# A change to a kernel

A Trainium2 kernel in raw Bass. Each change is traced through the code before it is run; then its result is given, and at the end why.

## The inputs

From the reference program:

~~~python
kernel_name = 'mk_sandwich_d1_jaxref_r4_d1c13b'
_drawn_inputs = setup_inputs
def setup_inputs(seed: int=0):
    np.random.seed(seed)
    _w = jnp.asarray
    def _L0_attn_setup():
        import jax, jax.numpy as jnp
        import numpy as np
        EMBED_DIM = 512
        NUM_HEADS = 16
        HEAD_DIM = EMBED_DIM // NUM_HEADS
        WINDOW = 128
        THETA = 10000.0
        def _rope_cos_sin(seq_len, dim, dtype):
            inv_freq = 1.0 / THETA ** (jnp.arange(0, dim, 2, dtype=jnp.float32) / dim)
            t = jnp.arange(seq_len, dtype=jnp.float32)
            angles = t[:, None] * inv_freq[None, :]
            angles = jnp.repeat(angles, 2, axis=-1)
            return (jnp.cos(angles).astype(dtype), jnp.sin(angles).astype(dtype))
        def _rotate_half(x):
            x2 = x.reshape(*x.shape[:-1], x.shape[-1] // 2, 2)
            rot = jnp.stack([-x2[..., 1], x2[..., 0]], axis=-1)
            return rot.reshape(x.shape)
        key = jax.random.key(seed)
        k1, k2, k3, k4 = jax.random.split(key, 4)
        x = jax.random.normal(k1, (2, 512, EMBED_DIM), dtype=jnp.float32)
        scale = 1.0 / np.sqrt(EMBED_DIM)
        W_qkv = jax.random.normal(k2, (EMBED_DIM, 3 * EMBED_DIM), dtype=jnp.float32) * scale
        W_out = jax.random.normal(k3, (EMBED_DIM, EMBED_DIM), dtype=jnp.float32) * scale
        b_out = jax.random.normal(k4, (EMBED_DIM,), dtype=jnp.float32) * 0.01
        return {'x': x, 'W_qkv': W_qkv, 'W_out': W_out, 'b_out': b_out}
    _L0_attn_in = _L0_attn_setup()
    def _L0_ffn_setup():
        import jax, jax.numpy as jnp
        import numpy as np
        D_MODEL = 512
        D_EXPERT = 2048
        EPS = 1e-08
        def ternary_quant(w):
            scale = jnp.mean(jnp.abs(w)) + EPS
            q = jnp.clip(jnp.round(w / scale), -1.0, 1.0) * scale
            return w + jax.lax.stop_gradient(q - w)
        key = jax.random.key(seed)
        k_x, k_up, k_gate, k_down = jax.random.split(key, 4)
        std_in = 1.0 / np.sqrt(D_MODEL)
        std_exp = 1.0 / np.sqrt(D_EXPERT)
        return {'x': jax.random.normal(k_x, (4, 512, D_MODEL), dtype=jnp.float32), 'W_up': jax.random.normal(k_up, (D_EXPERT, D_MODEL), dtype=jnp.float32) * std_in, 'W_gate': jax.random.normal(k_gate, (D_EXPERT, D_MODEL), dtype=jnp.float32) * std_in, 'W_down': jax.random.normal(k_down, (D_MODEL, D_EXPERT), dtype=jnp.float32) * std_exp}
    _L0_ffn_in = _L0_ffn_setup()
    _d = {'L0_attn_x': _L0_attn_in['x'], 'L0_attn_W_qkv': _L0_attn_in['W_qkv'], 'L0_attn_W_out': _L0_attn_in['W_out'], 'L0_attn_b_out': _L0_attn_in['b_out'], 'L0_ffn_W_up': _L0_ffn_in['W_up'], 'L0_ffn_W_gate': _L0_ffn_in['W_gate'], 'L0_ffn_W_down': _L0_ffn_in['W_down']}
    _x0 = _d['L0_attn_x']
    _d['L0_attn_x'] = jax.random.normal(jax.random.fold_in(jax.random.key(seed), 1), (2, 2048, 512), dtype=_x0.dtype)
    del _x0
    return _d
def setup_inputs(seed=0):
    import zlib
    import numpy as np
    out = dict(_drawn_inputs(seed))
    spreads = {}
    factors = {}
    for name, (base, spread) in spreads.items():
        noise = np.random.default_rng([zlib.crc32(name.encode()), seed]).standard_normal(out[name].shape)
        drawn = base * np.exp(spread * noise) if base else spread * noise
        out[name] = jnp.asarray(drawn.astype(out[name].dtype))
    for name, factor in factors.items():
        out[name] = (out[name] * factor).astype(out[name].dtype)
    return out
~~~

## The kernel

This version passes the check below. Parts that the changes do not touch are left out, as marked.

~~~python
from contextlib import ExitStack
import numpy as np
import concourse.bass as bass
from concourse import mybir
P = 128
F32 = mybir.dt.float32
F16 = mybir.dt.float16
F8 = mybir.dt.float8e4
I32 = mybir.dt.int32
ALU = mybir.AluOpType
ACT = mybir.ActivationFunctionType
AX = mybir.AxisListType
D = 512
H = 16
HD = D // H
WINDOW = P
F = 2048
BATCH, SEQ = 2, 2048
TOK = BATCH * SEQ
MT = 512
NM = TOK // MT
TT = MT // P
DC = D // P
FC = F // P
NG = H // 4
STEPS = TT * 2
UNITS = NG * STEPS
ALL_UNITS = NM * UNITS
VALUES = 2 * HD + 1
PER_BATCH = SEQ // MT
EPS = 1e-5
QKV_SCALE = 32.0
P_SCALE = 2.0 ** 14
XN_SCALE = 2.0 ** 10
H_SCALE = 2.0 ** -3
NEG = -1.0e38
LAG = 3
LEAD = 2
PARTS, TURNED = 2, 4
HT = 2
HALVES = 2 * NM
PAIRS = FC // 2
ALL_PAIRS = HALVES * PAIRS
HELD = 3
ACTIVE = 3
KEPT = TT + 1
WIDE = 2
DOWN_LAG = 2
FF_FIRST = 58
BY_PE = FF_FIRST
TAIL = ALL_UNITS + LAG + 2
END = FF_FIRST + 2 * (ALL_PAIRS + DOWN_LAG) + 8
CHUNK = 512
CHUNKS = D * F // P // CHUNK
PIECE = 2 * CHUNK
PIECES = D * F // P // PIECE
SUM_AT = [-1, -1, -1, -1, -1, -1, 2, 3,
          14, 17, 22, 23, 24, 25, 27, 28,
          33, 36, 38, 40, 45, 47, 49, 50]
LOAD_AT = [-1, -1, -1, -1, -1, -1, -1, -1,
           5, 7, 9, 11, 13, 15, 16, 18,
           28, 30, 35, 37, 41, 43, 45, 47]
UP_CUTS = [6, 6, 7, 7, 8, 8, 8, 9, 9, 9, 11, 14, 16, 17, 18, 19]
UP_SIGNS = [8, 9, 10, 11, 13, 16, 21, 22]
X_STATS = [8, 9, 11, 13]
IN_HEAD = 6
HOME = [8, 9, 3, 2, 1, 4, 0, 5,
        6, 7, 8, 9, 3, 2, 1, 4,
        0, 5, 6, 7, 3, 2, 1, 4]
EARLY = 56
LOW_FIRST = (22, 23, 52)
FEWER_PROBS = 60
T_BY_DMA, OT_BY_DMA = 3, 1
U16 = mybir.dt.uint16
WARM_UP = [14, 0, 4, 2, 3, 12]
ROUNDER = 1.5 * 2.0 ** 23
FILLER = [
    [("Q", 2, (0, 1))],
    [("Q", 2, (2, 3))],
    [("K", 2, (0, 1))],
    [("K", 2, (2, 3))],
    [("V", 1, (0, 1))],
    [("V", 1, (2, 3)), ("OT", 3, ())],
    [("Y", 0, (0, 1))],
    [("Y", 0, (2, 3))],
    [("Y", 1, (0, 1))],
    [("Y", 1, (2, 3))],
    [("V", 2, (0, 1))],
    [("V", 2, (2, 3))],
    [("Q", 3, (0, 1))],
    [("Q", 3, (2, 3)), ("K", 3, (0,))],
    [("K", 3, (1, 2))],
    [("K", 3, (3,)), ("Y", 2, (0,))],
    [("Y", 2, (1, 2))],
    [("Y", 2, (3,)), ("V", 3, (0,))],
    [("V", 3, (1, 2, 3))],
    [("T", 0, ()), ("T", 1, ())],
    [("T", 2, ()), ("T", 3, ())],
    [("Q", 0, (0, 1, 2))],
    [("Q", 0, (3,)), ("K", 0, (0, 1))],
    [("K", 0, (2, 3))],
    [("Y", 3, (0, 1))],
    [("Y", 3, (2, 3))],
    [("Q", 1, (0, 1))],
    [("Q", 1, (2, 3)), ("K", 1, (0,))],
    [("K", 1, (1, 2, 3))],
    [("V", 0, (0, 1, 2))],
    [("V", 0, (3,)), ("V", 1, (0, 1))],
    [("V", 1, (2, 3))],
]
LATER_FILLER = [
    [("Q", 2, (0, 1))],
    [("Q", 2, (2, 3))],
    [("V", 2, (0, 1))],
    [("V", 2, (2, 3))],
    [("K", 2, (0, 1))],
    [("K", 2, (2, 3))],
    [("V", 3, (0, 1))],
    [("V", 3, (2, 3))],
    [("Y", 0, (0, 1))],
    [("Y", 0, (2, 3))],
    [("Y", 1, (0, 1))],
    [("Y", 1, (2, 3))],
    [("Q", 3, (0, 1))],
    [("Q", 3, (2, 3))],
    [("K", 3, (0, 1))],
    [("K", 3, (2, 3))],
    [("Y", 2, (0, 1))],
    [("Y", 2, (2, 3))],
    [("Y", 3, (0, 1))],
    [("Y", 3, (2,))],
    [("Y", 3, (3,))],
    [("Q", 0, (0, 1, 2))],
    [("Q", 0, (3,)), ("K", 0, (0, 1))],
    [("K", 0, (2, 3))],
    [("Q", 1, (0, 1))],
    [("Q", 1, (2, 3))],
    [("K", 1, (0, 1))],
    [("K", 1, (2, 3))],
    [("V", 0, (0, 1))],
    [("V", 0, (2, 3))],
    [("V", 1, (0, 1))],
    [("V", 1, (2, 3))],
]
SPLIT_X = [11, 13, 15, 17]
MERGE_X = [19, 19, 20, 20]
SPLIT_O = [28, 30, 32, 36]
MERGE_O = [30, 32, 34, 38]
FIRST_JOBS = [("Q", 2), ("K", 2), ("V", 1), ("Q", 3), ("K", 3), ("V", 2), ("V", 3)]
FIRST_CHUNKS = [(kind, idx, c) for kind, idx in FIRST_JOBS for c in range(TT)]
FIRST_FILLER = [[(kind, idx, (c,)) for n, (kind, idx, c) in enumerate(FIRST_CHUNKS) if n * 2 // 3 == u]
                for u in range(19)] + [
    [("T", 0, ()), ("T", 1, ())],
    [("T", 2, ()), ("T", 3, ())],
    [("Q", 0, (0, 1, 2))],
    [("Q", 0, (3,)), ("K", 0, (0, 1))],
    [("K", 0, (2, 3))],
    [],
    [("Q", 1, (0,))],
    [("Q", 1, (1, 2))],
    [("Q", 1, (3,)), ("K", 1, (0,))],
    [("K", 1, (1, 2))],
    [("K", 1, (3,)), ("OT", 0, ()), ("OT", 1, ())],
    [("OT", 2, ()), ("V", 0, (0, 1))],
    [("V", 0, (2, 3))],
]
BEFORE = ([("T", t) for t in range(TT)]
          + [("Q", 0), ("K", 0), ("V", 0), ("Q", 1), ("K", 1)])
SUM_SLOTS = {5: 0, 30: 1, 52: 2}
def keys_at(U):
    i, u = divmod(U, UNITS)
    return (1,) if i % PER_BATCH == 0 and u // 2 % TT == 0 else (0, 1)
def seen(ap, U):
    first = keys_at(U)[0]
    return ap.rearrange("p (a k q) -> p a k q", k=2, q=P)[:, :, first:, :]
def carried(n):
    return [m for m in range(n) if m % 2 == n % 2 and (m // NG + 1) % PER_BATCH]
def tile_of(kind, idx, i, u):
    if kind == "Y" or (kind, idx) == ("OT", 3):
        return i - 1
    if kind == "T" or kind == "V" and u >= 24 or kind in ("Q", "K") and idx <= 1:
        return i + 1
    return i
def pieces_at(s):
    i, u = divmod(s, UNITS)
    if i > NM:
        return []
    table = FIRST_FILLER if i == 0 else FILLER if i == 1 else LATER_FILLER
    pieces = [(kind, idx, tile_of(kind, idx, i, u), chunks) for kind, idx, chunks in table[u]]
    sums = [("M", SUM_SLOTS[s], 0, ())] if s in SUM_SLOTS else []
    pieces = [p for p in pieces if not turned_by_dma(p[0], p[2])]
    pieces = [p for p in pieces if 0 <= p[2] < NM and not (i == 0 and (p[2] < 0 or p[:3] in PREPARED))]
    return pieces + sums if any(p[0] == "T" for p in pieces) else sums + pieces
def turned_by_dma(kind, tile):
    return kind == "T" and tile >= T_BY_DMA or kind == "OT" and tile >= OT_BY_DMA
def planes_at(s, slots_x, slots_o):
    i, u = divmod(s, UNITS)
# ... lines 198 to 203 stand in the diff
    return max((V for V in range(max(0, U - 4), U) if prob_home(V) == prob_home(U)), default=None)
PREPARED = [(kind, idx, 0) for kind, idx in BEFORE]
JOBS = list(PREPARED)
ENDS = [[] for _ in range(END)]
STARTS = [[] for _ in range(END)]
for _s in range(END):
    for _p in pieces_at(_s):
        if _p[:3] not in JOBS:
            JOBS.append(_p[:3])
            STARTS[_s].append(_p[:3])
        if _p[3] in ((), ) or _p[3][-1] == TT - 1:
            ENDS[_s].append(_p[:3])
NUMBER = {job: n for n, job in enumerate(JOBS)}
assert [j for e in ENDS for j in e] == JOBS[len(BEFORE):]
ENDED = {job: s for s, e in enumerate(ENDS) for job in e}
def last_with_three_banks():
    return max(n for n, job in enumerate(JOBS) if job in PREPARED or ENDED[job] <= FF_FIRST - 3)
THREE = last_with_three_banks()
BANK, PRIOR = [], []
for _n in range(len(JOBS)):
    BANK.append(_n % 3 if _n <= THREE else [b for b in (0, 1) if b != (BANK[-1] if BANK[-1] < 2 else BANK[-2])][0])
    PRIOR.append(max((m for m in range(_n) if BANK[m] == BANK[_n]), default=None))
SPLITS = [job for s in range(END) for job in planes_at(s, SPLIT_X, SPLIT_O)]
SPLIT_NUMBER = {job: n for n, job in enumerate(SPLITS)}
def slots_without_jobs():
    used = [s for s in range(END) if pieces_at(s)]
    gap = max(zip(used, used[1:]), key=lambda pair: (pair[1] - pair[0], pair[1]))
    return gap[0] + 2, gap[1]
NO_JOBS = slots_without_jobs()
def ff_first_slot(half):
    return FF_FIRST + 2 * PAIRS * half
def ff_jobs_at(s):
    jobs = []
    q, odd = divmod(s - FF_FIRST, 2)
    if 0 <= q < ALL_PAIRS:
        jobs.append(("G" if odd else "U", q))
    return jobs
FF_JOBS, FF_BANK, FF_PRIOR = [], [], []
for _s in range(END):
    for _job in ff_jobs_at(_s):
        _n = len(FF_JOBS)
        FF_JOBS.append(_job)
        if _s < NO_JOBS[0] or NO_JOBS[1] <= _s < TAIL:
            FF_BANK.append(2)
        elif _s < TAIL:
            FF_BANK.append([2, 0, 1][(_s - NO_JOBS[0]) % 3])
        else:
            FF_BANK.append([3, 4, 2][_n % 3])
        FF_PRIOR.append(max((m for m in range(_n) if FF_BANK[m] == FF_BANK[_n]), default=None))
FF_NUMBER = {job: n for n, job in enumerate(FF_JOBS)}
def last_job(bank, before):
    return [j for n, j in enumerate(JOBS) if BANK[n] == bank and (j in PREPARED or ENDED[j] < before)][-1]
def ff_before(job):
    n = NUMBER[job]
    if job in PREPARED or PRIOR[n] is None or not (ENDED[JOBS[PRIOR[n]]] if JOBS[PRIOR[n]] in ENDED else 0) < NO_JOBS[0] <= ENDED[job]:
        return None
    return [j for m, j in enumerate(FF_JOBS) if FF_BANK[m] == BANK[n]][-1]
def value_slot(n):
    return (n + 1) % KEPT
def last_unit_of_token_tile(n):
    i, t = divmod(n, TT)
    return i * UNITS + (NG - 1) * STEPS + 2 * t + 1
def at_least(engine, semaphore, value):
    if value > 0:
        engine.wait_ge(semaphore, value)
def high_units(s):
    if s < BY_PE:
        return [s - 1] if s else []
    return ([s - 1] if s == BY_PE > 0 else []) + ([s] if s < ALL_UNITS else [])
def layer(nc, x, w_qkv, w_out, b_out, w_up, w_gate, w_down, cos_t, sin_t, bands, ident_in, out):
    with ExitStack() as ctx:
        def sb(name, shape, dt=F32):
            return ctx.enter_context(nc.sbuf_tensor(name, shape, dt))
        def ps(name):
            return ctx.enter_context(nc.psum_tensor(name, [P, 512], F32))
        def sem(name):
            return ctx.enter_context(nc.semaphore(name))
        def sems(name, count):
            return [sem(f"{name}{k}") for k in range(count)]
        W = sb("W", [P, 3, DC, D])
        Wo = sb("Wo", [P, DC, D])
        ternary = [sb("up_q", [P, DC, F], F8), sb("gate_q", [P, DC, F], F8), sb("down_q", [P, FC, D], F8)]
        up_q, gate_q, down_q = ternary
        flat = [t[:].rearrange("p c n -> p (c n)") for t in ternary]
        ident = sb("ident", [P, P])
        minus_half = sb("minus_half", [P, TT])
# ... lines 290 to 304 left out
        Vp = sb("Vp", [P, NG, KEPT, 4, VALUES], F16)
# ... lines 306 to 310 left out
        o_raw = sb("o_raw", [P, 2, 4, HD])
        rinv = sb("rinv", [P, 2, 4])
        o_n = sb("o_n", [P, NG, TT, 4, HD])
# ... lines 314 to 347 left out
        J_ps = [ps(f"J{b}") for b in range(3)]
        S_ps = [ps("S0"), ps("S1")]
        O_ps = ps("O")
        Y_ps = [ps("Y0"), ps("Y1")]
        FF_ps = [J_ps[0], J_ps[1], J_ps[2], S_ps[0], S_ps[1]]
# ... lines 353 to 366 left out
        p_hi_done, p_lo_done, av_done = sem("p_hi_done"), sem("p_lo_done"), sem("av_done")
        o_read, o_inv, o_norm = sem("o_read"), sem("o_inv"), sem("o_norm")
# ... lines 369 to 430 left out
                engine.wait_ge(job_full, NUMBER[("K", NG - 1, tile - 1)] + 1)
            else:
                engine.wait_ge(job_full, NUMBER[("Y", TT - 1, tile - 1)] + 1)
        def emptied(engine, job):
            kind, idx, tile = job
            if kind in ("Q", "K"):
                at_least(engine, swap_done, 2 * (tile * NG + idx) + (1 if kind == "Q" else 2))
            elif kind == "V":
                at_least(engine, v_lo_done, tile * NG + idx + 1)
            elif kind == "OT":
                at_least(engine, oT_done, tile * NG + idx + 1)
            elif kind == "T":
                if (idx, tile) in ((0, 0), (1, 0)):
                    at_least(engine, first_xnT, idx + 1)
                else:
                    at_least(engine, xnT_done, tile * TT + idx - 1)
            elif kind == "Y":
                at_least(engine, y_copied, tile * TT + idx + 1)
            elif kind == "M":
                at_least(engine, total_done, idx + 1)
        def ff_emptied(engine, job):
            kind, n = job
            if kind == "U":
                at_least(engine, su_done, n + 1)
            elif kind == "G":
                at_least(engine, hid_done, n + 1)
        def value_places(job, bank):
            kind, idx, tile = job
            if tile < WIDE:
                at = Vp[:, idx, 1 - tile:1 - tile + TT]
                src = bank[:].rearrange("p (t h d) -> p t h d", t=TT, h=4)
            else:
                at = Vp[:, :, value_slot(tile * TT + idx)]
                src = bank[:].rearrange("p (g h d) -> p g h d", g=NG, h=4)
            return at[:, :, :, 0:HD], at[:, :, :, HD:2 * HD], src
# ... lines 466 to 499 left out
        def pack_q_row(engine, row, g):
            engine.dma_start(Qp[row * HD:(row + 1) * HD, g % 2],
                             spill[0, row // 2].rearrange("(h d) t -> d h t", h=4)).then_inc(q_packed, 16)
        def pack_k_row(engine, row, g):
            engine.dma_start(Kp[row * HD:(row + 1) * HD, g % 2],
# ... lines 505 to 509 left out
        def _(sp):
# ... lines 511 to 514 left out
            def load_x1(tile, t):
# ... lines 516 to 518 left out
                at_least(sp, stored[k], 16 * (tile // 2))
# ... lines 520 to 524 left out
            def turn_hidden_input(n):
                half, t = divmod(n, HT)
                sp.wait_ge(xs_lo_done, n + 1)
                at_least(sp, gate_done, (half - 1) * PAIRS)
# ... lines 529 to 532 left out
            def turn(U):
                at_least(sp, av_done, U + 1 - TURNED)
# ... lines 535 to 542 left out
            def spill_q(i, g):
                n = i * NG + g
                sp.wait_ge(r_lo_done, 2 * n + 1)
                at_least(sp, q_packed, 64 * n)
                sp.dma_start(spill[0].rearrange("s p t -> p s t"), split[:, 0]).then_inc(q_spilled, 16)
            def pack_q(i, g):
                n = i * NG + g
                sp.wait_ge(q_spilled, 16 * (n + 1))
                at_least(sp, score_done, (n - 1) * STEPS)
                for row in range(4):
                    pack_q_row(sp, row, g)
            def spill_k(i, g):
                n = i * NG + g
                sp.wait_ge(r_lo_done, 2 * n + 2)
                at_least(sp, k_packed, 64 * n)
                sp.dma_start(spill[1].rearrange("s p t -> p s t"), split[:, 1]).then_inc(k_spilled, 16)
            def pack_k(i, g):
                n = i * NG + g
                sp.wait_ge(k_spilled, 16 * (n + 1))
                at_least(sp, score_done, (n - 1) * STEPS)
                at_least(sp, k_carried[g % 2], 16 * len(carried(n)))
# ... lines 564 to 651 left out
        def _(pool):
            pool.memset(ones, 1.0).then_inc(ones_set, 1)
            pool.memset(minus_half[:], -0.5).then_inc(set_up, 1)
            pool.memset(Vp[:, :, :, :, 2 * HD:], 1.0).then_inc(set_up, 1)
# ... lines 656 to 744 left out
            def normalise(K):
# ... lines 746 to 749 left out
                pool.wait_ge(o_inv, K + 1)
                pool.wait_ge(o_read, K + 1)
                pool.tensor_tensor(o_n[:, g, t, :, :], o_raw[:, K % 2],
                                   rinv[:, K % 2, :].unsqueeze(2).to_broadcast([P, 4, HD]), ALU.mult).then_inc(o_norm, 1)
# ... lines 754 to 822 left out
        def _(act):
            def empty(job):
                kind, g, tile = job
                number = NUMBER[job]
                bank = J_ps[BANK[number]]
                n = tile * NG + g
                if kind == "V":
# ... lines 830 to 834 left out
                    high, low, src = value_places(job, bank)
# ... lines 836 to 840 left out
                elif kind == "OT":
                    act.wait_ge(job_full, number + 1)
                    nc.scalar.activation(oT[:, g, :], bank[:], ACT.Copy).then_inc(oT_done, 1)
                elif kind == "T":
                    act.wait_ge(job_full, number + 1)
                    src = bank[:].rearrange("p (c q) -> p c q", c=DC)
# ... lines 847 to 869 left out
            def rotated_high(job):
# ... lines 871 to 874 left out
                at_least(act, (q_spilled, k_spilled)[a], 16 * n)
# ... lines 876 to 886 left out
            def p_high(U):
                if U < BY_PE:
                    act.wait_ge(pt_done, U + 1)
                    at_least(act, av_done, U + 1 - TURNED)
# ... lines 891 to 909 left out
            def ff_layer_norm(n):
                t = n % HT
                act.wait_ge(f_shift, n // HT + 1)
                at_least(act, xs_lo_done, n)
# ... lines 914 to 923 left out
            def gate_curve(q):
# ... lines 925 to 927 left out
                at_least(act, h_lo_done, q - ACTIVE + 1)
                nc.scalar.activation(sig[:, q % ACTIVE, :], FF_ps[FF_BANK[FF_NUMBER[("U", q)]]][:], ACT.Tanh,
                                     scale=sig_scale[:]).then_inc(sig_done, 1)
            def hidden_high(q):
# ... lines 932 to 934 left out
                at_least(act, down_done, 2 * (q - HELD + 1))
                nc.scalar.activation(h[:, q % HELD, 0, :], sig[:, q % ACTIVE, :], ACT.Copy).then_inc(h_hi_done, 1)
            def z_copy(n):
                half, t = divmod(n, HT)
                act.wait_ge(down_done, 2 * (half * PAIRS + PAIRS - 1) + t + 1)
                at_least(act, o_done, n + 1 - HT)
# ... lines 941 to 952 left out
            def absolute_sum(m):
                act.wait_ge(raw_loaded[HOME[m]], 16 * turn_at_home(m))
                at_least(act, abs_done, m)
# ... lines 956 to 965 left out
            for job in PREPARED[2:TT]:
# ... lines 967 to 1034 left out
        def _(dve):
# ... lines 1036 to 1042 left out
            def empty(job):
                kind, g, tile = job
                number = NUMBER[job]
                bank = J_ps[BANK[number]]
                n = tile * NG + g
                if kind in ("Q", "K"):
# ... lines 1049 to 1051 left out
                    if n:
                        at_least(dve, r_lo_done, 2 * n + a - 1)
                    at_least(dve, rot_done, 2 * n + a)
                    nc.vector.tensor_tensor(rot[:, a, :], bank[:], cosT[:], ALU.mult).then_inc(cos_done, 1)
                    nc.vector.stream_shuffle(swp[:], bank[:], [d ^ 1 for d in range(HD)]).then_inc(swap_done, 1)
# ... lines 1057 to 1062 left out
                elif kind == "V":
                    dve.wait_ge(v_hi_done, n + 1)
                    high, low, src = value_places(job, bank)
                    if tile == 0:
                        nc.vector.scalar_tensor_tensor(low, src, w_scale[:], high,
                                                       ALU.mult, ALU.subtract).then_inc(v_lo_done, 1)
                    else:
                        nc.vector.tensor_tensor(low, src, high, ALU.subtract).then_inc(v_lo_done, 1)
                elif kind == "Y":
                    m = tile * TT + g
                    if m == 0:
                        dve.wait_ge(bias_in, 16)
                    dve.wait_ge(job_full, number + 1)
                    at_least(dve, x1_done, m - 1)
                    nc.vector.scalar_tensor_tensor(y_sb[:, m % 2, :], bank[:], o_scale[:], bias_bc[:],
                                                   ALU.mult, ALU.add).then_inc(y_copied, 1)
                elif kind == "M":
                    mean_of(g, number, bank)
            def mean_of(n, number, bank):
                at = slice(n, n + 1)
                dve.wait_ge(job_full, number + 1)
                nc.vector.tensor_reduce(total[:, at], bank[:, 0:PIECES], AX.X, ALU.add).then_inc(total_done, 1)
                dve.wait_ge(total_done, n + 1)
                nc.vector.tensor_scalar(w_mean[:, at], total[:, at], 1.0 / (D * F), 1e-8,
                                        ALU.mult, ALU.add).then_inc(mean_done, 1)
                dve.wait_ge(mean_done, n + 1)
                nc.vector.reciprocal(inv_mean[:, at], w_mean[:, at]).then_inc(inverses, 1)
                if n == 2:
                    nc.vector.tensor_scalar(sig_scale[:], w_mean[:, 0:1], 0.5 / XN_SCALE, None, ALU.mult).then_inc(means, 1)
                    nc.vector.tensor_tensor(mean_prod[:, 0:1], w_mean[:, 0:1], w_mean[:, 1:2], ALU.mult).then_inc(means, 1)
                    dve.wait_ge(means, 2)
                    nc.vector.tensor_tensor(mean_prod[:, 1:2], mean_prod[:, 0:1], w_mean[:, 2:3], ALU.mult).then_inc(means, 1)
                    dve.wait_ge(means, 3)
                    nc.vector.tensor_scalar(y_scale[:], mean_prod[:, 1:2], 1.0 / H_SCALE, None, ALU.mult).then_inc(means, 1)
                    dve.wait_ge(means, 4)
                    nc.vector.tensor_tensor(y_scale_sq[:], y_scale[:], y_scale[:], ALU.mult).then_inc(means, 1)
            def merge_words(job):
                may_merge(dve, job)
                out, halves = merge(job)
                nc.vector.tensor_copy(out, halves).then_inc(x_merged if job[0] == "T" else o_merged, 1)
            def logits(U):
                begin = keys_at(U)[0] * P
                dve.wait_ge(score_done, U + 1)
                if prob_prior(U) is not None:
                    dve.wait_ge(p_lo_done, prob_prior(U) + 1)
                for a in range(2):
                    e = nc.vector.tensor_tensor_reduce(
                        out=prob[:, prob_home(U), a, begin:], in0=S_ps[U % 2][:, a * 2 * P + begin:(a + 1) * 2 * P],
                        in1=band[:, begin:], scale=neg_score_scale[:], scalar=3.0e38,
                        op0=ALU.add, op1=ALU.min, accum_out=peak[:, prob_home(U), a:a + 1])
                e.then_inc(logit_done, 1)
            def p_low(U):
                dve.wait_ge(p_hi_done, U + 1)
                if U < BY_PE:
                    nc.vector.scalar_tensor_tensor(seen(turned[:, U % TURNED, 4:8, :].rearrange("p c q -> p (c q)"), U),
                                                   seen(PT_ps[U % 2][:], U), P_SCALE,
                                                   seen(turned[:, U % TURNED, 0:4, :].rearrange("p c q -> p (c q)"), U),
                                                   ALU.mult, ALU.subtract).then_inc(p_lo_done, 1)
                else:
                    nc.vector.scalar_tensor_tensor(seen(parts[:, U % PARTS, 1, :], U),
                                                   seen(prob[:, prob_home(U)].rearrange("p h k -> p (h k)"), U),
                                                   P_SCALE, seen(parts[:, U % PARTS, 0, :], U),
                                                   ALU.mult, ALU.subtract).then_inc(p_lo_done, 1)
# ... lines 1126 to 1134 stand in the diff
                dve.wait_ge(y_copied, n + 1)
                nc.vector.bn_stats(st_y[:, t, :], y_sb[:, n % 2, :]).then_inc(y_stats, 1)
                dve.wait_ge(y_stats, n + 1)
                nc.vector.bn_aggr(mv_y[:, t, :], st_y[:, t, :]).then_inc(y_mv, 1)
            def ff_statistics(n):
                t = n % HT
                dve.wait_ge(x1_done, n + 1)
                nc.vector.bn_stats(st_f[:, t, :], X1[:, n % (2 * TT), :]).then_inc(f_stats, 1)
                dve.wait_ge(f_stats, n + 1)
                nc.vector.bn_aggr(mv_f[:, t, :], st_f[:, t, :]).then_inc(f_mv, 1)
            def ff_low(n):
                dve.wait_ge(xs_hi_done, n + 1)
                nc.vector.scalar_tensor_tensor(xs[:, 1, :], xf[:], XN_SCALE, xs[:, 0, :],
                                               ALU.mult, ALU.subtract).then_inc(xs_lo_done, 1)
            def gated(q):
                dve.wait_ge(sig_done, q + 1)
                nc.vector.scalar_tensor_tensor(sig[:, q % ACTIVE, :], sig[:, q % ACTIVE, :], 1.0,
                                               FF_ps[FF_BANK[FF_NUMBER[("U", q)]]][:],
                                               ALU.add, ALU.mult).then_inc(su_done, 1)
            def hidden(q):
                dve.wait_ge(su_done, q + 1)
                dve.wait_ge(gate_done, q + 1)
                nc.vector.scalar_tensor_tensor(sig[:, q % ACTIVE, :], FF_ps[FF_BANK[FF_NUMBER[("G", q)]]][:],
                                               0.5 * H_SCALE / XN_SCALE ** 2, sig[:, q % ACTIVE, :],
                                               ALU.mult, ALU.mult).then_inc(hid_done, 1)
            def hidden_low(q):
                dve.wait_ge(h_hi_done, q + 1)
                nc.vector.tensor_tensor(h[:, q % HELD, 1, :], sig[:, q % ACTIVE, :], h[:, q % HELD, 0, :],
                                        ALU.subtract).then_inc(last_lo_done, 1)
            def last_statistics(n):
                t = n % HT
                at = slice(t, t + 1)
                half = n // HT
                dve.wait_ge(down_done, 2 * (half * PAIRS + PAIRS - 1) + t + 1)
                nc.vector.bn_stats(st_z[:, t, :], Y_ps[t][:]).then_inc(z_stats, 1)
                dve.wait_ge(z_stats, n + 1)
                nc.vector.bn_aggr(mv_z[:, t, :], st_z[:, t, :]).then_inc(z_mv, 1)
                dve.wait_ge(z_mv, n + 1)
                nc.vector.tensor_scalar(var_z[:, at], mv_z[:, t, 1:2], y_scale_sq[:], EPS, ALU.mult, ALU.add).then_inc(z_var, 1)
                nc.vector.tensor_scalar(minus_mean_z[:, at], mv_z[:, t, 0:1], -1.0, None, ALU.mult).then_inc(z_var, 1)
            def last_root(n):
                at = slice(n % HT, n % HT + 1)
                dve.wait_ge(z_pow, n + 1)
                nc.vector.tensor_scalar(rstd_z[:, at], pow_z[:, at], y_scale[:], None, ALU.mult).then_inc(z_rstd, 1)
            def finish(n):
                k = n % (2 * TT)
                t = n % HT
                dve.wait_ge(z_rstd, n + 1)
                dve.wait_ge(z_done, n + 1)
                nc.vector.scalar_tensor_tensor(X1[:, k, :], y2[:, t, :], rstd_z[:, t:t + 1], X1[:, k, :],
                                               ALU.mult, ALU.add).then_inc(o_done, 1)
            def z_statistics(n):
                t = n % HT
                dve.wait_ge(z_copied, n + 1)
                nc.vector.bn_stats(st_z[:, t, :], y2[:, t, :]).then_inc(z_stats, 1)
                dve.wait_ge(z_stats, n + 1)
                nc.vector.bn_aggr(mv_z[:, t, :], st_z[:, t, :]).then_inc(z_mv, 1)
            for half in range(2):
                for t in range(2 * half, 2 * half + 2):
                    layer_norm_stats(0, t)
                layer_norm_moments(0, range(2 * half, 2 * half + 2))
            for t in range(2):
                job = ("T", t, 0)
                dve.wait_ge(job_full, NUMBER[job] + 1)
                nc.vector.tensor_copy(xnT[:, :, t * P:(t + 1) * P],
                                      J_ps[BANK[NUMBER[job]]][:].rearrange("p (c q) -> p c q", c=DC)).then_inc(first_xnT, 1)
# ... lines 1201 to 1218 left out
            nc.vector.reciprocal(p2_inv[:], p2[:]).then_inc(scales, 1)
# ... lines 1220 to 1223 left out
            nc.vector.tensor_scalar(neg_score_scale[:], p2_sq[:], -float(np.float32(HD ** -0.5)) / QKV_SCALE ** 2,
# ... lines 1225 to 1235 left out
            for job in PREPARED[TT + 2:-1]:
                empty(job)
            empty(PREPARED[-1])
# ... lines 1239 to 1263 left out
                for kind, t, tile in ENDS[s - 1] if s >= 1 else ():
                    if kind == "Y":
                        y_statistics(tile * TT + t)
                for half in range(HALVES):
                    first = ff_first_slot(half)
                    for t in range(HT):
                        if s == first - 11 + 2 * t:
                            ff_statistics(half * HT + t)
                        if s == first - 6 + 3 * t:
                            ff_low(half * HT + t)
                        if s == first + 2 * (PAIRS + DOWN_LAG) - 2 + t + 1 and half < HALVES - 1:
                            z_statistics(half * HT + t)
                q, odd = divmod(s - FF_FIRST, 2)
                if 0 <= q < ALL_PAIRS:
                    if odd:
                        hidden(q)
                    else:
                        gated(q)
            hidden_low(ALL_PAIRS - 1)
            for t in range(HT):
                last_statistics((HALVES - 1) * HT + t)
            for t in range(HT):
                last_root((HALVES - 1) * HT + t)
                finish((HALVES - 1) * HT + t)
        @block.tensor
        def _(pe):
            def score(U):
                i, u = divmod(U, UNITS)
                g, t, pair = u // STEPS, u // 2 % TT, u % 2
                if u % STEPS == 0:
                    n = i * NG + g
                    pe.wait_ge(q_packed, 64 * (n + 1))
                    pe.wait_ge(k_packed, 64 * (n + 1))
                at_least(pe, logit_done, U - 1)
                for a in range(2):
                    head = 2 * pair + a
                    q = Qp[:, g % 2, head, t * P:(t + 1) * P]
                    at = a * 2 * P
                    if t == 0:
                        if 0 in keys_at(U):
                            pe.matmul(S_ps[U % 2][:, at:at + P], q, Kc[:, 4 * g + head, :], start=True, stop=True)
                        e = pe.matmul(S_ps[U % 2][:, at + P:at + 2 * P], q, Kp[:, g % 2, head, 0:P],
                                      start=True, stop=True)
                    else:
                        e = pe.matmul(S_ps[U % 2][:, at:at + 2 * P], q, Kp[:, g % 2, head, (t - 1) * P:(t + 1) * P],
                                      start=True, stop=True)
                e.then_inc(score_done, 1)
            def transpose_probs(U):
                pe.wait_ge(exp_done, U + 1)
                at_least(pe, p_lo_done, U - 1)
                for a in [2 * half + k for half in range(2) for k in keys_at(U)]:
                    e = pe.transpose(PT_ps[U % 2][:, a * P:(a + 1) * P],
                                     prob[:, prob_home(U), a // 2, (a % 2) * P:(a % 2 + 1) * P], ident[:])
                e.then_inc(pt_done, 1)
            def weighted_values(U):
                i, u = divmod(U, UNITS)
                g, t, pair = u // STEPS, u // 2 % TT, u % 2
                if i < WIDE and u % STEPS == 0:
                    pe.wait_ge(v_lo_done, i * NG + g + 1)
                if i >= WIDE and g == 0 and pair == 0:
                    pe.wait_ge(v_lo_done, i * TT + t + 1)
                if U < BY_PE:
# ... lines 1326 to 1337 stand in the diff
                        e = pe.matmul(dst, turned[:, U % TURNED, 4 * part + 2 * a + key_tile, :], v,
                                      start=(n == 0), stop=(n == len(blocks) - 1))
                e.then_inc(av_done, 1)
            def work(kind, g, tile, chunks):
                dst = J_ps[BANK[NUMBER[(kind, g, tile)]]]
                e = None
                if kind == "V":
                    if 0 in chunks:
                        pe.wait_ge(wv_in[0], 16)
                        pe.wait_ge(wv_in[1], 16)
                        x_turned(pe, tile)
                    if tile >= WIDE:
                        for c in chunks:
                            e = pe.matmul(dst[:], xnT[:, c, g * P:(g + 1) * P], W[:, 2, c, :],
                                          start=(c == 0), stop=(c == DC - 1))
                        return e if DC - 1 in chunks else None
                    for t in chunks:
                        for c in range(DC):
                            e = pe.matmul(dst[:, t * P:(t + 1) * P], xnT[:, c, t * P:(t + 1) * P],
                                          W[:, 2, c, g * P:(g + 1) * P], start=(c == 0), stop=(c == DC - 1))
                    return e if TT - 1 in chunks else None
                if kind == "Q" and g == 0 and 0 < tile < T_BY_DMA:
                    for piece in [2 * c + k for c in chunks for k in range(2)]:
                        half, c = divmod(piece, DC)
                        if c == 0 and half == 0:
                            pe.wait_ge(w_in[0], 16)
                            first_two_turned(pe, tile)
                        if c == 0 and half == 1:
                            x_turned(pe, tile)
                        at = slice(half * 2 * P, (half + 1) * 2 * P)
                        e = pe.matmul(dst[:, at], W[:, 0, c, 0:P], xnT[:, c, at],
                                      start=(c == 0), stop=(c == DC - 1))
                    return e if DC - 1 in chunks else None
                if kind in ("Q", "K"):
                    part = "QK".index(kind)
                    if 0 in chunks:
                        pe.wait_ge(w_in[part], 16)
                        x_turned(pe, tile)
                    for c in chunks:
                        e = pe.matmul(dst[:], W[:, part, c, g * P:(g + 1) * P], xnT[:, c, :],
                                      start=(c == 0), stop=(c == DC - 1))
                    return e if DC - 1 in chunks else None
                if kind == "Y":
                    if 0 in chunks:
                        pe.wait_ge(wo_in, 16)
                        pe.wait_ge(oT_done, NG)
                        if tile >= OT_BY_DMA:
                            merged(pe, ("OT", NG - 1, tile))
                    for c in chunks:
                        e = pe.matmul(dst[:], oT[:, c, g * P:(g + 1) * P], Wo[:, c, :],
                                      start=(c == 0), stop=(c == NG - 1))
                    return e if NG - 1 in chunks else None
                if kind == "M":
                    pe.wait_ge(abs_done, PIECES * (g + 1))
                    return pe.matmul(dst[:, 0:PIECES], ones, partial[:, g, :], start=True, stop=True)
                if kind == "OT":
                    pe.wait_ge(o_norm, (tile * NG + g + 1) * TT)
                    src = [o_n[:, g, t].rearrange("p h d -> p (h d)") for t in range(TT)]
                else:
                    pe.wait_ge(xn_done, tile * TT + g + 1)
                    src = [x_in[:, g, c * P:(c + 1) * P] for c in range(DC)]
                for t in range(TT):
                    e = pe.transpose(dst[:, t * P:(t + 1) * P], src[t], ident[:])
                return e
            def keep_busy(count):
                for _ in range(count):
                    pe.matmul(O_ps[:, 0:P], ones, ones, start=True, stop=True)
            def fill(kind, g, tile, chunks):
                n = NUMBER[(kind, g, tile)]
                if 0 in chunks or not chunks:
                    if PRIOR[n] is not None:
                        emptied(pe, JOBS[PRIOR[n]])
                    if ff_before((kind, g, tile)) is not None:
                        ff_emptied(pe, ff_before((kind, g, tile)))
                e = work(kind, g, tile, chunks)
                if e is not None:
                    e.then_inc(job_full, 1)
            def ff_work(job):
                kind, q = job
                n = FF_NUMBER[job]
                dst = FF_ps[FF_BANK[n]]
                if FF_PRIOR[n] is not None:
                    ff_emptied(pe, FF_JOBS[FF_PRIOR[n]])
                elif FF_BANK[n] <= 2:
                    emptied(pe, last_job(FF_BANK[n], NO_JOBS[0]))
                else:
                    pe.wait_ge(logit_done, ALL_UNITS)
                half, pair = divmod(q, PAIRS)
                if pair == 0:
                    for t in range(HT):
                        pe.wait_ge(ff_turned[t], 16 * (half + 1))
                if half == 0:
                    matrix = 0 if kind == "U" else 1
                    pe.wait_ge(cut_done, PIECES * (matrix + 1))
                w = up_q if kind == "U" else gate_q
                for a in range(2):
                    c = 2 * pair + a
                    for k in range(DC):
                        for part in range(2):
                            e = pe.matmul(dst[:, a * HT * P:(a + 1) * HT * P], w[:, k, c * P:(c + 1) * P],
                                          xT[:, half % 2, :, part * DC + k, :],
                                          start=(k == 0 and part == 0), stop=(k == DC - 1 and part == 1))
                e.then_inc(up_done if kind == "U" else gate_done, 1)
            def down(q, t):
                half, pair = divmod(q, PAIRS)
                pe.wait_ge(h_lo_done, min(q + 1, ALL_PAIRS - 1))
                if q == ALL_PAIRS - 1:
                    pe.wait_ge(last_lo_done, 1)
                if q == 0:
                    pe.wait_ge(p_lo_done, BY_PE)
                if half == 0:
                    pe.wait_ge(cut_done, 2 * PIECES + pair + 1)
                if pair == 0:
                    at_least(pe, z_copied, (half - 1) * HT + t + 1)
                for a in range(2):
                    for part in range(2):
                        e = pe.matmul(Y_ps[t][:], h[:, q % HELD, part, (a * HT + t) * P:(a * HT + t + 1) * P],
                                      down_q[:, 2 * pair + a, :],
                                      start=(pair == 0 and a == 0 and part == 0),
                                      stop=(pair == PAIRS - 1 and a == 1 and part == 1))
                e.then_inc(down_done, 1)
            pe.wait_ge(ones_set, 1)
            keep_busy(WARM_UP[0])
            pe.wait_ge(ident_loaded, 16)
            pe.wait_ge(set_up, 3)
            for kind, g, tile in PREPARED:
                whole = () if kind == "T" else (0, 1, 2, 3)
                fill(kind, g, tile, whole)
                if kind == "T":
                    keep_busy(WARM_UP[g + 1])
            keep_busy(WARM_UP[-1])
            score(0)
            score(1)
            for s in range(END):
                if 1 <= s <= BY_PE:
                    transpose_probs(s - 1)
                if s + 2 < ALL_UNITS:
# ... lines 1475 to 1484 left out
def rope_tables():
    inv_freq = np.float32(1.0) / np.power(np.float32(10000.0), np.arange(0, HD, 2, dtype=np.float32) / np.float32(HD))
    angle = (np.arange(SEQ, dtype=np.float32)[:, None] * inv_freq[None, :]).astype(np.float64)
    sign = np.where(np.arange(HD) % 2 == 0, -1.0, 1.0)
    cos = np.repeat(np.cos(angle), 2, axis=1)
    sin = np.repeat(np.sin(angle), 2, axis=1) * sign
    def by_tile(t):
        t = np.tile(t.T.astype(np.float32), (P // HD, 1))
# ... lines 1493 to 1523 left out
~~~

## The check

Each version is built for the chip and then run in the instruction-level simulator with its race detector on. The run must end, and the outputs must be finite and agree with the reference within bounds. A version can fail by a data race, a semaphore race, a deadlock, NaN or inf, wrong values, a read of memory that it has not written, or a refusal by the build. The simulator fills memory that was never written with NaN and refuses most reads of bytes that still belong to an earlier tile. The race detector takes semaphore waits and drains, with what follows from them, as order. Queue order serves between TensorE's matmuls and transposes, except in the row-tile case below; on another engine it does not order a compute instruction's write after an earlier compute instruction's read, whatever the distance. It also counts as data races, when nothing orders them, two engines on one PSUM bank and 32-partition quadrant, reads included; two matmuls from different row tiles of one tiling mode into one bank and quadrant; and two Pool instructions in which different Q7 cores both read or both write the same 16 partitions, the cores being counted from each operand's start partition. A wait on an engine's compute instruction covers its earlier compute instructions. Most reads of SBUF or PSUM bytes last written under another tensor's name are refused, padding included.

## Change 1, to the kernel above

~~~diff
--- before.py
+++ after.py
@@ -198,6 +198,8 @@
     x = [("T", t, i + 1) for t in range(TT) if u == slots_x[t]]
     o = [("OT", g, tile) for tile in range(NM) for g in range(NG) if s == tile * UNITS + slots_o[g]]
     return [job for job in x + o if job[2] < NM and turned_by_dma(job[0], job[2])]
+def o_home(U):
+    return 2 if U % 2 else U // 2 % 2
 def prob_home(U):
     return U % 4 if U < FEWER_PROBS else U % 3
 def prob_prior(U):
@@ -1126,9 +1128,12 @@
             def sum_halves(K):
                 dve.wait_ge(av_done, 2 * K + 2)
                 at_least(dve, o_norm, K - 1)
-                sums = O_ps[:, 0:4 * VALUES].rearrange("p (h w) -> p h w", h=4)
-                nc.vector.reciprocal(rinv[:, K % 2, :], sums[:, :, 2 * HD]).then_inc(o_inv, 1)
-                nc.vector.tensor_reduce(o_raw[:, K % 2], sums[:, :, 0:2 * HD].rearrange("p h (s d) -> p h d s", s=2),
+                homes = O_ps[:, 0:6 * VALUES].rearrange("p (r a w) -> p r a w", r=3, a=2)
+                sums = homes[:, o_home(2 * K):3:o_home(2 * K + 1) - o_home(2 * K)]
+                nc.vector.reciprocal(rinv[:, K % 2, :].rearrange("p (r a) -> p r a", a=2),
+                                     sums[:, :, :, 2 * HD]).then_inc(o_inv, 1)
+                nc.vector.tensor_reduce(o_raw[:, K % 2].rearrange("p (r a) d -> p r a d", a=2),
+                                        sums[:, :, :, 0:2 * HD].rearrange("p r a (s d) -> p r a d s", s=2),
                                         AX.X, ALU.add).then_inc(o_read, 1)
             def y_statistics(n):
                 t = n % TT
@@ -1326,12 +1331,11 @@
                     pe.wait_ge(p_lo_done, U + 1)
                 else:
                     pe.wait_ge(p_turned[U % TURNED], 16 * ((U - BY_PE) // TURNED + 1))
-                if pair == 0:
-                    at_least(pe, o_inv, U // 2)
-                    at_least(pe, o_read, U // 2)
+                at_least(pe, o_inv, U // 2 + pair - 1)
+                at_least(pe, o_read, U // 2 + pair - 1)
                 for a in range(2):
                     head = 2 * pair + a
-                    dst = O_ps[:, head * VALUES:(head + 1) * VALUES]
+                    dst = O_ps[:, (2 * o_home(U) + a) * VALUES:(2 * o_home(U) + a + 1) * VALUES]
                     blocks = [(key_tile, part) for part in range(2) for key_tile in keys_at(U)]
                     for n, (key_tile, part) in enumerate(blocks):
                         v = Vp[:, g, value_slot(i * TT + t - 1 + key_tile), head, :]
~~~

### Trace

1. The hunks, in order.
 - New `o_home(U)`: odd U gives 2, even U gives U//2 % 2.
 - `sum_halves(K)` views `O_ps[:, 0:6 * VALUES]` as three homes of two heads, takes two of them by a stepped slice, and reads them in `reciprocal` (into `rinv`) and `tensor_reduce` (into `o_raw`).
 - `weighted_values(U)`: the wait on `o_inv` and `o_read` goes from U//2 (pair 0 only) to U//2 + pair - 1 on both pairs. `dst` moves from column head*65 to (2*o_home+a)*65. Everything stays in the one PSUM bank `O_ps`.

2. Space and addresses. VALUES = 65, so six regions take 390 fp32 columns, 1560 bytes of the 2048-byte bank.
 - U=0: home 0, columns 0..129. U=1: home 2, columns 260..389.
 - U=2: home 1, columns 130..259. U=3: home 2.
 - U=254: K=127, home 1. U=255: home 2.

 All matmul outputs fit in the bank.

3. Does the reader pick the same homes? For K=0 the slice is 0:3:2, homes 0 and 2. For K=1 it is 1:3:1, homes 1 and 2. For K=127 it is again 1:3:1. Home order is pair 0 then pair 1, so (r a) is the head order 0..3, as `rinv` and `o_raw` had it. Values land as before.

4. Are the operands legal? For even K the reduce input has free dims r (step 260), a (65), d (1) and s (32), with counts 2, 2, 32, 2. That is four free dims beside the partition. The Trainium skill describes an operand as a start address with a 4-D set of step/count pairs and a separate channel count, so four fit. Outputs go to SBUF, and each instruction has one tensor input from PSUM. The output `p r a d` has three free dims.

5. Accumulation bits. Each `start=True` clears bits over the whole bank and quadrants, not the data. Each head's blocks run from start to stop consecutively on TensorE with no other group in `O_ps` open between them, so a later group clears only the bits of finished groups. The `keep_busy` matmuls in the same bank come before the loop. Closed by the `n == 0` and `len(blocks) - 1` flags.

6. Byte reuse under the new waits.
 - Pair 0 of K waits for K-1, meaning the reads of K-2 are over. Home K%2 was last used by K-2, so its bytes are free.
 - Pair 1 of K waits for K, meaning the reads of K-1 are over. Home 2 was last used by K-1, so its bytes are free too.

 No byte is overwritten before it is read. U=0 and U=1 have thresholds -1 and 0, which `at_least` skips. The waits are weaker than before in sequence, so they add no cycle.

7. Does the bank itself stay exclusive? With K=1, U=2, the PE writes columns 130..259 on all 128 partitions after waiting for only `o_inv >= 0`. DVE's `sum_halves(0)` reads columns 0..129 and 260..389 on the same partitions once `av_done >= 2`, which U=1 satisfies. These columns are disjoint but share one bank and all four quadrants. The Trainium skill's PSUM page says that a TensorE write and a VectorE read on one bank and quadrant collide even at disjoint columns. The old wait U//2 = 1 ordered this pair; the new one does not. The question is whether something else does.

8. First candidate: `p_lo_done >= U + 1`, a DVE increment, which covers DVE instructions ahead of it. It covers `sum_halves(K-1)` only if that stands before `p_low(2K)` in DVE's queue. `sum_halves(K-1)` needs the values of unit 2K-1. `high_units` and LAG = 3 suggest that `p_low(U)` sits at step U or U+1, while unit 2K-1's values come around slot 2K+2, so `p_low(2K)` precedes the read. The DVE and PE loop bodies are left out in part, so this placement is inferred from the constants.

9. Second candidate: `score(s+2)` waits `logit_done >= s + 1`. With values at slot V+3, slot 2K+3 waits for `logits(2K+3)`. That covers `sum_halves(K-1)` if DVE issues it before those logits, and not if after. The unprinted loop decides this mid-run, so it cannot be closed there.

10. The end of the run removes that candidate. ALL_UNITS = 256; `if s + 2 < ALL_UNITS` stops scores after slot 253. Take U=254 (K=127), by LAG at slot 257; unit 253 is at slot 256. Between those two groups the PE issues no score. What other waits does it have?
 - The `p_turned` wait for U=254 comes from a DMA that follows the probabilities of 254, whose DVE part is around step 254.
 - `ff_work` waits for the earlier user of its bank. Jobs end with Y of tile 6 near slot 244 and restart with Y of tile 7 at 264, so `NO_JOBS` spans 246..264 and the banks rotate by three. Slots 256 and 257 wait for gated or hidden work of steps 253 and 254.
 - Here `down` waits on `h_lo_done`, which concerns earlier hidden work.

11. Could `sum_halves(126)` stand before those DVE instructions? It waits `av_done >= 254`, reached by unit 253 at slot 256. The PE reaches that slot only through earlier scores needing later logits, up to score 255 with `logits(253)`, and through feed-forward waits on steps up to 252. A placement ahead of those would stall, and the passing version does not. So the read stands after those and, by LAG, likely after the DVE work of steps 253 and 254 too, and none of the step 10 waits is shown to cover it. The new `o_inv >= 126` covers only `sum_halves(125)`.

12. In the other direction, DVE's read waits only for `av_done >= 254`; the write for U=254 gives `av_done` 255, so the read does not follow the write either. Pair 1 has no such gap: `o_inv >= K` and `o_read >= K` hold it until the previous reads end.

13. Weighing: addresses, shapes, homes and accumulation hold. The weak place is pair 0's matmul into `O_ps` while DVE may still read the previous K in the same bank and quadrants. Three homes separate the bytes but not the bank. The tail leaves no printed wait ordering the two, and mid-run is open too unless the unprinted DVE order covers it. The forecast is a PSUM bank conflict reported as a data race; the remaining doubt is the unprinted loop order.

Verdict before the run: it fails with a data race (chance of passing: 12 in 100).

### Result

The version failed with a data race.

~~~text
PsumBankConflict: PSUM bank conflict (core 0): DVE READ(O) and the earlier PE WRITE(O) both use PSUM bank 5, partitions 0-31, and nothing orders them: the earlier instruction is PE instruction #142 and engine DVE is only synchronized with PE instructions through #125.
Prior Instruction I-11565 :  PE Matmult out=[dt.float32@O_set+195:[[512, 128], [1, 65]]] in=[dt.float16@Vp_set+585:[[5200, 128], [1, 65]], dt.float16@turned_set+2432:[[4096, 128], [1, 128]]] start_tensor_calc=False stop_tensor_calc=False tile_size=(128, 128) tile_position=(0, 0) 
Current Instruction I-7486 : DVE Reciprocal wait:S[av_done]>=2 out=[dt.float32@rinv_set:[[8, 128], [1, 4]]] in=[dt.float32@O_set+64:[[512, 128], [260, 2], [65, 2]]]  update:S[o_inv]++1
~~~

## Why change 1 failed

Another version passed the same check. Against the failing version:

~~~diff
--- before.py
+++ after.py
@@ -70,6 +70,7 @@
 EARLY = 56
 LOW_FIRST = (22, 23, 52)
 FEWER_PROBS = 60
+O_TWICE, O_ALONE = 12, 27
 T_BY_DMA, OT_BY_DMA = 3, 1
 U16 = mybir.dt.uint16
 WARM_UP = [14, 0, 4, 2, 3, 12]
@@ -198,8 +199,8 @@
     x = [("T", t, i + 1) for t in range(TT) if u == slots_x[t]]
     o = [("OT", g, tile) for tile in range(NM) for g in range(NG) if s == tile * UNITS + slots_o[g]]
     return [job for job in x + o if job[2] < NM and turned_by_dma(job[0], job[2])]
-def o_home(U):
-    return 2 if U % 2 else U // 2 % 2
+def o_in_third(K):
+    return K < O_TWICE and K % 2 == 1
 def prob_home(U):
     return U % 4 if U < FEWER_PROBS else U % 3
 def prob_prior(U):
@@ -221,9 +222,16 @@
 def last_with_three_banks():
     return max(n for n, job in enumerate(JOBS) if job in PREPARED or ENDED[job] <= FF_FIRST - 3)
 THREE = last_with_three_banks()
+STARTED = {job: s for s, started in enumerate(STARTS) for job in started}
+def bank_of(n, job):
+    if job in PREPARED:
+        return n % 3
+    if STARTED[job] < O_ALONE or n > THREE:
+        return [b for b in (0, 1) if b != (BANK[-1] if BANK[-1] < 2 else BANK[-2])][0]
+    return (BANK[-1] + 1) % 3
 BANK, PRIOR = [], []
-for _n in range(len(JOBS)):
-    BANK.append(_n % 3 if _n <= THREE else [b for b in (0, 1) if b != (BANK[-1] if BANK[-1] < 2 else BANK[-2])][0])
+for _n, _job in enumerate(JOBS):
+    BANK.append(bank_of(_n, _job))
     PRIOR.append(max((m for m in range(_n) if BANK[m] == BANK[_n]), default=None))
 SPLITS = [job for s in range(END) for job in planes_at(s, SPLIT_X, SPLIT_O)]
 SPLIT_NUMBER = {job: n for n, job in enumerate(SPLITS)}
@@ -1128,12 +1136,10 @@
             def sum_halves(K):
                 dve.wait_ge(av_done, 2 * K + 2)
                 at_least(dve, o_norm, K - 1)
-                homes = O_ps[:, 0:6 * VALUES].rearrange("p (r a w) -> p r a w", r=3, a=2)
-                sums = homes[:, o_home(2 * K):3:o_home(2 * K + 1) - o_home(2 * K)]
-                nc.vector.reciprocal(rinv[:, K % 2, :].rearrange("p (r a) -> p r a", a=2),
-                                     sums[:, :, :, 2 * HD]).then_inc(o_inv, 1)
-                nc.vector.tensor_reduce(o_raw[:, K % 2].rearrange("p (r a) d -> p r a d", a=2),
-                                        sums[:, :, :, 0:2 * HD].rearrange("p r a (s d) -> p r a d s", s=2),
+                bank = J_ps[2] if o_in_third(K) else O_ps
+                sums = bank[:, 0:4 * VALUES].rearrange("p (h w) -> p h w", h=4)
+                nc.vector.reciprocal(rinv[:, K % 2, :], sums[:, :, 2 * HD]).then_inc(o_inv, 1)
+                nc.vector.tensor_reduce(o_raw[:, K % 2], sums[:, :, 0:2 * HD].rearrange("p h (s d) -> p h d s", s=2),
                                         AX.X, ALU.add).then_inc(o_read, 1)
             def y_statistics(n):
                 t = n % TT
@@ -1331,11 +1337,16 @@
                     pe.wait_ge(p_lo_done, U + 1)
                 else:
                     pe.wait_ge(p_turned[U % TURNED], 16 * ((U - BY_PE) // TURNED + 1))
-                at_least(pe, o_inv, U // 2 + pair - 1)
-                at_least(pe, o_read, U // 2 + pair - 1)
+                K = U // 2
+                if pair == 0:
+                    if K == 1:
+                        emptied(pe, last_job(2, 0))
+                    at_least(pe, o_inv, K - 1 if K <= O_TWICE else K)
+                    at_least(pe, o_read, K - 1 if K <= O_TWICE else K)
+                bank = J_ps[2] if o_in_third(K) else O_ps
                 for a in range(2):
                     head = 2 * pair + a
-                    dst = O_ps[:, (2 * o_home(U) + a) * VALUES:(2 * o_home(U) + a + 1) * VALUES]
+                    dst = bank[:, head * VALUES:(head + 1) * VALUES]
                     blocks = [(key_tile, part) for part in range(2) for key_tile in keys_at(U)]
                     for n, (key_tile, part) in enumerate(blocks):
                         v = Vp[:, g, value_slot(i * TT + t - 1 + key_tile), head, :]
@@ -1411,6 +1422,9 @@
                 if 0 in chunks or not chunks:
                     if PRIOR[n] is not None:
                         emptied(pe, JOBS[PRIOR[n]])
+                    if BANK[n] == 2 and (kind, g, tile) not in PREPARED:
+                        pe.wait_ge(o_inv, O_TWICE)
+                        pe.wait_ge(o_read, O_TWICE)
                     if ff_before((kind, g, tile)) is not None:
                         ff_emptied(pe, ff_before((kind, g, tile)))
                 e = work(kind, g, tile, chunks)
~~~

The message names sum_halves(0)'s Reciprocal: it waits `av_done` >= 2 and reads `O` from column 64 with steps 260 and 65, which are homes 0 and 2. The PE write at `O_set+195` is unit 2: `turned` offset 2432 = 2*1024 + 3*128, and column 195 = (2*1+1)*65, the second head of home 1.

Unit 2 has pair 0 and K = 1, so `at_least(pe, o_inv, U // 2 + pair - 1)` asks for 0 and does not wait. The old line asked for 1, which put the write after sum_halves(0). The columns are disjoint, but `O_ps` is one bank and both accesses span all partitions. DVE's order reaches PE #125, short of the write at #142.

The deciding rule is in the message and on the skill page for PSUM: a TensorE write and a VectorE read on one bank and quadrant must be ordered even at disjoint columns.

The repair cures it. Odd K below 12 go to `J_ps[2]`, so the early K - 1 wait meets the other bank. From K = 13 the wait is K again. `emptied(pe, last_job(2, 0))`, the new `bank_of` and the `O_TWICE` waits in `fill` keep other users of that bank apart.

A run on a chip would be harmed whenever the two overlap: the page measures an error and wrong read data at disjoint columns. This kernel was not run on one.

The trace in hindsight. Step 7 decided it: it names unit 2 against sum_halves(0), `o_inv >= 0`, and the bank shared at disjoint columns, the very pair in the message. Its figures recount: columns 130..259 hold 195, and the old threshold was 1.

Step 12's "waits only" leaves out the `o_norm` wait in `sum_halves`, which comes from Pool's `normalise` of an earlier K. Steps 8 and 9 left mid-run order open because the loop bodies are left out; the message settles that nothing orders the pair at K = 1. Steps 8, 10 and 11 rest on slot placements inferred from LAG and the constants; the tail race that steps 10 to 12 argue for was neither needed nor shown. The addresses in steps 2 and 3 agree with the printed operand, +64 with steps 260 and 65. Step 4's worry over the operands is settled: the build went through.

To carry over. When a change splits a PSUM accumulator into column regions and loosens the wait that kept its reader and TensorE apart, check order by bank and quadrant, because disjoint columns of one bank still collide.
